# GRU, selective feed-forward layer, context mixture, and 64-expert top-8 routed layer

A Trainium2 kernel in raw Bass, and a series of changes to it. Each change is traced through the code, then its result is given.

The kernel runs five stages over 4 sequences of 512 tokens: a GRU into `hist`, a feed-forward layer whose output replaces the selected tokens, a context mixture of one shared and two chosen experts per batch, routing tables with a shared expert, and 64 routed experts. State stays in SBUF as `xT` and `hist`, with features on partitions; matmuls write the eight PSUM banks, and ScalarE and VectorE evacuate them. Each stage opens one `nc.Block` with a program for each engine that it uses, and explicit semaphores order the engines inside it. The expert stage streams weights through a four-slot ring in `arena`, gathers token rows by indirect DMA, and adds weighted results into `out` by accumulating indirect DMA.

## The inputs

The reference program's inputs, by name, type and shape:

~~~text
x: float32 [4, 512, 256]
cond_1024: float32 [4, 256]
L0_cond_W_z: float32 [256, 256]
L0_cond_U_z: float32 [256, 256]
L0_cond_C_z: float32 [256, 256]
L0_cond_b_z: float32 [256]
L0_cond_W_r: float32 [256, 256]
L0_cond_U_r: float32 [256, 256]
L0_cond_C_r: float32 [256, 256]
L0_cond_b_r: float32 [256]
L0_cond_W: float32 [256, 256]
L0_cond_U: float32 [256, 256]
L0_cond_C: float32 [256, 256]
L0_cond_b: float32 [256]
L0_ffn_w_r: float32 [256, 1]
L0_ffn_b_r: float32 [1]
L0_ffn_W1: float32 [256, 1024]
L0_ffn_b1: float32 [1024]
L0_ffn_W2: float32 [1024, 256]
L0_ffn_b2: float32 [256]
L1_cond_gate_w: float32 [768, 4]
L1_cond_gate_b: float32 [4]
L1_cond_time_w: float32 [256, 8]
L1_cond_time_b: float32 [8]
L1_cond_ew1: float32 [4, 256, 1024]
L1_cond_eb1: float32 [4, 1024]
L1_cond_ew2: float32 [4, 1024, 256]
L1_cond_eb2: float32 [4, 256]
L1_cond_sw1: float32 [256, 1024]
L1_cond_sb1: float32 [1024]
L1_cond_sw2: float32 [1024, 256]
L1_cond_sb2: float32 [256]
L1_ffn_wg: float32 [64, 256]
L1_ffn_shared_w1: float32 [1536, 256]
L1_ffn_shared_w2: float32 [256, 768]
L1_ffn_expert_w1: float32 [64, 1536, 256]
L1_ffn_expert_w2: float32 [64, 256, 768]
~~~

## The kernel

This version passes the check below. Parts that the changes do not touch are left out, as marked.

~~~python
from contextlib import ExitStack
import numpy as np
import concourse.bass as bass
from concourse import mybir
F32 = mybir.dt.float32
BF16 = mybir.dt.bfloat16
F16 = mybir.dt.float16
U32 = mybir.dt.uint32
ALU = mybir.AluOpType
ACT = mybir.ActivationFunctionType
AX = mybir.AxisListType
P = 128
B, S, D = 4, 512, 256
KD = D // P
T = B * S
HID = 1024
KH = HID // P
GATES = 3
PARTS = 3
SEG = 16
SELECT = S // 2
NE0, TOP0 = 4, 2
REGIONS = ((0, 170), (170, 340), (340, 512))
NE, TOPK, FFN, CAP = 64, 8, 768, 160
KF = FFN // P
TILES = T // P
HALF = TILES // 2
ROW = D + NE
CAPS = ((0, P), (P, CAP))
WROW = KD * 2 * FFN + KF * D
ROUNDS = CAP // 8
RING = 4
EPS = float(np.finfo(np.float32).eps)
def program(nc, A, out):
    with ExitStack() as ctx:
        def sb(name, shape, dt=F32):
            return ctx.enter_context(nc.sbuf_tensor(name, shape, dt))
        def sem(name):
            return ctx.enter_context(nc.semaphore(name))
        bank = [ctx.enter_context(nc.psum_tensor(f"bank{i}", [P, 512], F32)) for i in range(8)]
        ctx_rows = nc.dram_tensor("ctx_rows", [T + CAP, ROW], F32, kind="Internal").ap()
        xT = sb("xT", [P, KD, B, S + SEG])
        hist = sb("hist", [P, KD, B, S])
        ident = sb("ident", [P, P])
        ones = sb("ones", [P, P])
        ones_bf = sb("ones_bf", [P, P], BF16)
        condT = sb("condT", [P, KD, B])
        slot_row = sb("slot_row", [P, 2])
        arena = sb("arena", [P, RING * WROW])
        def cut(at, *shape):
            n = int(np.prod(shape))
            v = arena[:, at:at + n]
            if len(shape) == 2:
                v = v.rearrange("p (a b) -> p a b", a=shape[0])
            return v
        s_x = sem("x_loaded")
        s_const = sem("const_loaded")
        gru(nc, sb, sem, A, bank, xT, hist, ident, ones, ones_bf, condT, slot_row, s_x, s_const)
        layer0_ffn(nc, sb, sem, A, bank, xT, hist, ident, ones_bf, cut)
        layer1_context(nc, sb, sem, A, bank, xT, hist, ident, ones, condT, cut)
        tables = routing(nc, sb, sem, A, bank, xT, hist, ident, ones, slot_row, cut, ctx_rows, out)
        experts(nc, sb, sem, A, bank, ident, arena, ctx_rows, out, *tables)
def gru(nc, sb, sem, A, bank, xT, hist, ident, ones, ones_bf, condT, slot_row, s_x, s_const):
    with ExitStack() as own:
        def t(name, shape, dt=F32):
            return own.enter_context(nc.sbuf_tensor(name, shape, dt))
        U = t("U", [P, GATES, KD, D])
        rest = t("rest", [P, GATES, KD, D])
        Us = t("Us", [P, GATES, PARTS, KD, D], BF16)
        W = t("W", [P, GATES, KD, D])
        C = t("C", [P, GATES, KD, D])
        bias = t("bias", [1, GATES, D])
        vb = t("vb", [B, GATES, D])
        which = t("which", [B, SEG * B])
        ring = t("ring", [P, 2 * SEG + 1, KD * B])
# ... lines 76 to 96 left out
        PART_OF = ((0, 1, 2), (0, 1))
        pre = [[bank[2 * g + q][:, 0:SEG * KD * B].rearrange("p (t m b) -> p t m b", t=SEG, m=KD)
                for q in range(2)] for g in range(GATES)]
        with nc.Block() as block:
            @block.sync
            def _(sp):
                for g, (_w, u, c, b) in enumerate(names):
                    sp.dma_start(U[:, g], A["L0_cond_" + u].rearrange("(k p) e -> p k e", p=P)).then_inc(s_w, 16)
                    sp.dma_start(C[:, g], A["L0_cond_" + c].rearrange("(k p) e -> p k e", p=P)).then_inc(s_w, 16)
                    sp.dma_start(W[:, g], A["L0_cond_" + _w].rearrange("(k p) e -> p k e", p=P)).then_inc(s_w, 16)
                    sp.dma_start(bias[:, g, :], A["L0_cond_" + b].rearrange("(a e) -> a e", a=1)).then_inc(s_w, 16)
                sp.dma_start(condT[:], A["condT"].rearrange("(k p) b -> p k b", p=P)).then_inc(s_w, 16)
                sp.dma_start(which[:], A["which"]).then_inc(s_w, 16)
            @block.scalar
            def _(act):
                for k in range(KD):
                    act.dma_start(xT[:, k, :, 0:S],
                                  A["xT"][k * P:(k + 1) * P, :].rearrange("p (b s) -> p b s", b=B)).then_inc(s_x, 16)
                act.dma_start(ident[:], A["ident"]).then_inc(s_const, 16)
                act.dma_start(slot_row[:], A["slot_row"]).then_inc(s_const, 16)
                act.wait_ge(s_v, 1)
                nc.scalar.activation(vb[:, 0:2].rearrange("p g e -> p (g e)"), bank[6][0:B, :], ACT.Copy)
                nc.scalar.activation(vb[:, 2], bank[7][0:B, 0:D], ACT.Copy).then_inc(s_vb, 1)
                with act.Fori(0, S // (2 * SEG)) as i:
                    n = i * (2 * SEG)
                    for j in range(2 * SEG):
                        q, jj = j // SEG, j % SEG
                        act.wait_ge(s_rp, n + (j + 1))
                        nc.scalar.activation(r[:], pre[0][q][:, jj].rearrange("p m b -> p (m b)"), ACT.Sigmoid).then_inc(s_r, 1)
                        act.wait_ge(s_zp, n + (j + 1))
                        nc.scalar.activation(z[:], pre[1][q][:, jj].rearrange("p m b -> p (m b)"), ACT.Sigmoid).then_inc(s_z, 1)
                        act.wait_ge(s_cp, n + (j + 1))
                        nc.scalar.activation(cand[:], pre[2][q][:, jj].rearrange("p m b -> p (m b)"), ACT.Tanh).then_inc(s_c, 1)
            @block.gpsimd
            def _(pool):
                nc.gpsimd.memset(xT[:, :, :, S:S + SEG], 0.0).then_inc(s_one, 1)
                nc.gpsimd.memset(ones[:], 1.0).then_inc(s_one, 1)
                nc.gpsimd.memset(ones_bf[:], 1.0).then_inc(s_one, 1)
                pool.sem_inc(s_hist, 2)
                with pool.Fori(0, S // (2 * SEG)) as i:
                    n = i * (2 * SEG)
                    for q in range(2):
                        pool.wait_ge(s_h, n + (q * SEG + SEG + 1))
                        nc.gpsimd.tensor_copy(
                            hist[:, :, :, bass.ds(n + q * SEG, SEG)].rearrange("p k b t -> p (k b) t"),
                            ring[:, 1 + q * SEG:1 + q * SEG + SEG, :].rearrange("p t c -> p c t")).then_inc(s_hist, 1)
            @block.vector
            def _(dve):
# ... lines 145 to 154 left out
                nc.vector.memset(h_part[:, 1], 0.0).then_inc(s_hlo, 1)
                dve.sem_inc(s_carry, 1)
                with dve.Fori(0, S // (2 * SEG)) as i:
                    n = i * (2 * SEG)
                    dve.wait_ge(s_carry, i + 1)
# ... lines 160 to 182 left out
                    nc.vector.tensor_copy(ring[:, 0], ring[:, 2 * SEG]).then_inc(s_carry, 1)
            @block.tensor
            def _(pe):
                pe.wait_ge(s_w, 16 * 14)
                pe.wait_ge(s_one, 3)
                for g in range(GATES):
                    o = bank[6][0:B, g * D:(g + 1) * D] if g < 2 else bank[7][0:B, 0:D]
                    for k in range(KD):
                        nc.tensor.matmul(o, condT[:, k], C[:, g, k], start=(k == 0), stop=False)
                    last = nc.tensor.matmul(o, ones[0:1, 0:B], bias[:, g], start=False, stop=True)
                last.then_inc(s_v, 1)
                pe.wait_ge(s_vb, 1)
                pe.wait_ge(s_x, 32)
                pe.wait_ge(s_const, 32)
                def input_terms(q, t0):
                    for g in range(GATES):
                        for m in range(KD):
                            o = pre[g][q][:, :, m, :]
                            cols = slice(m * P, (m + 1) * P)
                            for k in range(KD):
                                yield lambda o=o, g=g, k=k, m=m, cols=cols: nc.tensor.matmul(
                                    o, W[:, g, k, cols], xT[:, k, :, bass.ds(t0, SEG)].rearrange("p b t -> p t b"),
                                    start=(m == 0 and k == 0), stop=False, skip_group_check=True)
                            yield lambda o=o, g=g, cols=cols: nc.tensor.matmul(
                                o, vb[:, g, cols], which[:], start=False, stop=False, skip_group_check=True)
                def recur(g, q, jj, x, part):
                    for m in range(KD):
                        for k in range(KD):
                            for p in PART_OF[part]:
                                last = nc.tensor.matmul(pre[g][q][:, jj, m, :], Us[:, g, p, k, m * P:(m + 1) * P],
                                                        x[:, part, k * B:(k + 1) * B],
                                                        start=False, stop=False, skip_group_check=True)
                    return last
                for f in input_terms(0, 0):
                    f()
                pe.wait_ge(s_split, 4)
                with pe.Fori(0, S // (2 * SEG)) as i:
                    n = i * (2 * SEG)
                    for q in range(2):
# ... lines 222 to 236 left out
def layer0_ffn(nc, sb, sem, A, bank, xT, hist, ident, ones_bf, cut):
    with ExitStack() as own:
        def t(name, shape, dt=F32):
            return own.enter_context(nc.sbuf_tensor(name, shape, dt))
        W1 = cut(0, KD, HID)
        W2 = cut(KD * HID, KH, D)
        wr = t("wr", [P, KD])
        wr_rep = t("wr_rep", [P, KD, P])
        br = t("br", [P, 1])
        b1 = t("b1", [P, KH])
        b2 = t("b2", [P, KD])
        ws = t("ws", [P, S])
        wcol = t("wcol", [P, S // P])
        ge = t("ge", [P, S // P, S], BF16)
        mask = t("mask", [P, S], U32)
        hid = t("hid", [P, KH, S])
        blk = t("blk", [P, KD, S])
        sel = t("sel", [P, KD, S])
        s_w = sem("ffn_weights_loaded")
        s_rep = sem("router_weights_spread")
        s_sp, s_s = sem("scores_pre"), sem("scores_done")
        s_tp, s_t = sem("scores_turned"), sem("score_cols")
        s_ge, s_cnt, s_m = sem("compared"), sem("counted"), sem("mask_done")
        s_fp, s_f = sem("hidden_pre"), sem("hidden_done")
        s_dp, s_d = sem("block_pre"), sem("block_done")
        s_sel, s_y = sem("selected"), sem("layer0_done")
        s_pass = sem("ffn_waits_passed")
        with nc.Block() as block:
            @block.sync
            def _(sp):
                sp.dma_start(wr[:], A["L0_ffn_w_r"]).then_inc(s_w, 16)
                sp.dma_start(br[:], A["L0_ffn_b_r"].rearrange("(a o) -> a o", a=1).to_broadcast([P, 1])).then_inc(s_w, 16)
                sp.dma_start(b1[:], A["L0_ffn_b1"]).then_inc(s_w, 16)
                sp.dma_start(b2[:], A["L0_ffn_b2"]).then_inc(s_w, 16)
                sp.dma_start(W1, A["L0_ffn_W1"].rearrange("(k p) f -> p k f", p=P)).then_inc(s_w, 16)
                sp.dma_start(W2, A["L0_ffn_W2"].rearrange("(f p) d -> p f d", p=P)).then_inc(s_w, 16)
            @block.tensor
            def _(pe):
                pe.wait_ge(s_w, 96)
                pe.wait_ge(s_rep, KD)
                with pe.Fori(0, B) as b:
                    def state(k):
                        return hist[:, k, bass.ds(b, 1), :].rearrange("p b t -> p (b t)")
                    for k in range(KD):
                        last = nc.tensor.matmul(bank[0][:], wr_rep[:, k], state(k), start=(k == 0), stop=(k == KD - 1))
                    last.then_inc(s_sp, 1)
                    for f in range(KH):
                        if f >= 2:
                            pe.wait_ge(s_f, b * KH + (f - 1))
                        for k in range(KD):
                            last = nc.tensor.matmul(bank[3 + f % 2][:], W1[:, k, f * P:(f + 1) * P], state(k),
                                                    start=(k == 0), stop=(k == KD - 1))
                        last.then_inc(s_fp, 1)
                        if f == 1:
                            pe.wait_ge(s_s, b + 1)
                            for j in range(S // P):
                                last = nc.tensor.transpose(bank[1][:, j * P:(j + 1) * P], ws[:, j * P:(j + 1) * P], ident[:])
                            last.then_inc(s_tp, 1)
                        if f == 5:
                            pe.wait_ge(s_ge, b + 1)
                            for j in range(S // P):
                                last = nc.tensor.matmul(bank[2][:], ones_bf[:], ge[:, j], start=(j == 0), stop=(j == S // P - 1))
                            last.then_inc(s_cnt, 1)
                    for d in range(KD):
                        for f in range(KH):
                            if d == 0:
                                pe.wait_ge(s_f, b * KH + (f + 1))
                            last = nc.tensor.matmul(bank[5 + d][:], W2[:, f, d * P:(d + 1) * P], hid[:, f],
                                                    start=(f == 0), stop=(f == KH - 1))
                        last.then_inc(s_dp, 1)
            @block.scalar
            def _(act):
                act.wait_ge(s_w, 96)
                with act.Fori(0, B) as b:
                    act.wait_ge(s_sp, b + 1)
                    nc.scalar.activation(ws[:], bank[0][:], ACT.Identity, bias=br[:, 0:1]).then_inc(s_s, 1)
                    for f in range(KH):
                        act.wait_ge(s_fp, b * KH + (f + 1))
                        nc.scalar.activation(hid[:, f], bank[3 + f % 2][:], ACT.Gelu, bias=b1[:, f:f + 1]).then_inc(s_f, 1)
                    for d in range(KD):
                        act.wait_ge(s_dp, b * KD + (d + 1))
                        nc.scalar.activation(blk[:, d], bank[5 + d][:], ACT.Identity, bias=b2[:, d:d + 1]).then_inc(s_d, 1)
            @block.vector
            def _(dve):
                dve.wait_ge(s_w, 96)
                for k in range(KD):
                    nc.vector.tensor_copy(wr_rep[:, k], wr[:, k:k + 1].to_broadcast([P, P])).then_inc(s_rep, 1)
                with dve.Fori(0, B) as b:
                    dve.wait_ge(s_tp, b + 1)
                    nc.vector.tensor_copy(wcol[:], bank[1][:].rearrange("p (j c) -> p j c", c=P)[:, :, 0]).then_inc(s_t, 1)
                    dve.wait_ge(s_t, b + 1)
                    dve.wait_ge(s_s, b + 1)
                    for j in range(S // P):
                        last = nc.vector.tensor_scalar(ge[:, j], ws[:], wcol[:, j:j + 1], None, ALU.is_le)
                    last.then_inc(s_ge, 1)
                    dve.wait_ge(s_cnt, b + 1)
                    nc.vector.tensor_scalar(mask[:], bank[2][:], float(SELECT - 1), None, ALU.is_le).then_inc(s_m, 1)
                    dve.wait_ge(s_m, b + 1)
                    for d in range(KD):
                        h = hist[:, d, bass.ds(b, 1), :].rearrange("p b t -> p (b t)")
                        x = xT[:, d, bass.ds(b, 1), 0:S].rearrange("p b t -> p (b t)")
                        nc.vector.tensor_copy(sel[:, d], h).then_inc(s_sel, 1)
                        dve.wait_ge(s_sel, (b * KD + d) * 2 + 1)
                        dve.wait_ge(s_d, b * KD + (d + 1))
                        dve.sem_inc(s_pass, 1)
                        nc.vector.copy_predicated(sel[:, d], mask[:], blk[:, d]).then_inc(s_sel, 1)
                        dve.wait_ge(s_sel, (b * KD + d) * 2 + 2)
                        nc.vector.tensor_tensor(x, x, sel[:, d], ALU.add).then_inc(s_y, 1)
def layer1_context(nc, sb, sem, A, bank, xT, hist, ident, ones, condT, cut):
    with ExitStack() as own:
        def t(name, shape, dt=F32):
            return own.enter_context(nc.sbuf_tensor(name, shape, dt))
        FF = KD * HID + KH * D
        w1 = [cut(u * FF, KD, HID) for u in range(1 + TOP0)]
        w2 = [cut(u * FF + KD * HID, KH, D) for u in range(1 + TOP0)]
        b1 = t("eb1", [P, 1 + TOP0, KH])
        b2 = t("eb2", [P, 1 + TOP0, KD])
        hid = t("ehid", [P, KH, S])
        tmp = t("etmp", [P, KD, S])
        sums = t("sums", [P, 3, KD, B])
# ... lines 357 to 384 left out
        UN = 1 + TOP0
        with nc.Block() as block:
            @block.sync
            def _(sp):
                sp.dma_start(gw[:], A["L1_cond_gate_w"].rearrange("(c p) e -> p c e", p=P)).then_inc(s_w, 16)
                sp.dma_start(gb[:], A["L1_cond_gate_b"].rearrange("(a e) -> a e", a=1)).then_inc(s_w, 16)
                sp.dma_start(tw[:], A["L1_cond_time_w"].rearrange("(k p) e -> p k e", p=P)).then_inc(s_w, 16)
                sp.dma_start(tb[:], A["L1_cond_time_b"].rearrange("(a e) -> a e", a=1)).then_inc(s_w, 16)
                sp.dma_start(w1[0], A["L1_cond_sw1"].rearrange("(k p) f -> p k f", p=P)).then_inc(s_sw, 16)
                sp.dma_start(w2[0], A["L1_cond_sw2"].rearrange("(f p) d -> p f d", p=P)).then_inc(s_sw, 16)
                sp.dma_start(b1[:, 0], A["L1_cond_sb1"]).then_inc(s_sw, 16)
                sp.dma_start(b2[:, 0], A["L1_cond_sb2"]).then_inc(s_sw, 16)
                sp.wait_ge(s_idx, 1)
                for b in range(B):
                    for k in range(TOP0):
                        e = sp.value_load(idx[b:b + 1, k:k + 1], min_val=0, max_val=NE0 - 1)
                        u = 1 + k
                        if b:
                            sp.wait_ge(s_d, ((b - 1) * UN + u + 1) * KD)
                        one = bass.ds(e, 1)
                        sp.dma_start(w1[u], A["L1_cond_ew1"][one].rearrange("o (k p) f -> p (o k) f", p=P)).then_inc(s_ew[k], 16)
                        sp.dma_start(w2[u], A["L1_cond_ew2"][one].rearrange("o (f p) d -> p (o f) d", p=P)).then_inc(s_ew[k], 16)
                        sp.dma_start(b1[:, u], A["L1_cond_eb1"][one].rearrange("o p f -> p (o f)")).then_inc(s_ew[k], 16)
                        sp.dma_start(b2[:, u], A["L1_cond_eb2"][one].rearrange("o p k -> p (o k)")).then_inc(s_ew[k], 16)
# ... lines 409 to 447 left out
            def _(act):
                nc.scalar.activation(silu_c[:], condT[:], ACT.Silu).then_inc(s_silu, 1)
                act.wait_ge(s_g, 6)
                nc.scalar.activation(lg[:, 2], lg[:, 1], ACT.Exp, bias=sm[:, 0:1], accum_out=sm[:, 1:2]).then_inc(s_ex, 1)
                act.wait_ge(s_sw, 64)
                with act.Fori(0, B) as b:
                    for u in range(UN):
                        if u:
                            act.wait_ge(s_ew[u - 1], b * 64 + 64)
                        for f in range(KH):
                            act.wait_ge(s_fp, b * UN * KH + (u * KH + f + 1))
                            nc.scalar.activation(hid[:, f], bank[3 + f % 2][:], ACT.Gelu_apprx_tanh,
                                                 bias=b1[:, u, f:f + 1]).then_inc(s_f, 1)
                        for d in range(KD):
                            act.wait_ge(s_dp, b * UN * KD + (u * KD + d + 1))
                            o = tmp[:, d] if u else hist[:, d, bass.ds(b, 1), :].rearrange("p b t -> p (b t)")
                            if u:
                                act.wait_ge(s_add, b * TOP0 * KD + ((u - 1) * KD + d + 1))
                            nc.scalar.activation(o, bank[5 + d][:], ACT.Identity, bias=b2[:, u, d:d + 1]).then_inc(s_d, 1)
            @block.vector
            def _(dve):
                dve.sem_inc(s_add, KD)
                g = [0]
                def chain(ins):
                    g[0] += 1
                    ins.then_inc(s_g, 1)
                    dve.wait_ge(s_g, g[0])
# ... lines 475 to 489 left out
                nc.vector.memset(score[:], -1.0)
                nc.vector.tensor_tensor(lg[:, 1], lg[:, 0], mod[:, NE0:], ALU.add).then_inc(s_gin, 1)
                dve.wait_ge(s_gin, 2)
                nc.vector.tensor_reduce(sm[:, 0:1], lg[:, 1], AX.X, ALU.max, negate=True).then_inc(s_g, 1)
# ... lines 494 to 517 left out
                with dve.Fori(0, B) as b:
                    for k in range(TOP0):
                        for d in range(KD):
# ... lines 521 to 523 left out
                            for i, (a, z) in enumerate(REGIONS):
                                acc = hist[:, d, bass.ds(b, 1), a:z].rearrange("p b t -> p (b t)")
                                last = nc.vector.scalar_tensor_tensor(
                                    out=acc, in0=tmp[:, d, a:z], scalar=coef[:, bass.ds(b, 1), k, i:i + 1].rearrange("p b i -> p (b i)"),
                                    in1=acc, op0=ALU.mult, op1=ALU.add)
                            last.then_inc(s_add, 1)
                dve.wait_ge(s_add, KD + B * TOP0 * KD)
def routing(nc, sb, sem, A, bank, xT, hist, ident, ones, slot_row, cut, ctx_rows, out):
    tok = [sb(f"tok{c}", [b - a, NE], U32) for c, (a, b) in enumerate(CAPS)]
    with ExitStack() as own:
        def t(name, shape, dt=F32):
            return own.enter_context(nc.sbuf_tensor(name, shape, dt))
        TH = T // 2
        sw1 = cut(0, KD, 2 * FFN)
        sw2 = cut(KD * 2 * FFN, KF, D)
        at = KD * 2 * FFN + KF * D
        rows = cut(at, TILES, ROW)
        at += TILES * ROW
        act_f = cut(at, KF, S)
        at += KF * S
# ... lines 544 to 546 left out
        wg = t("wg", [P, KD, NE])
        gates = t("gates", [P, TILES, NE])
        left = t("left", [P, TILES, NE])
        top8 = t("top8", [P, TILES, TOPK])
        st = t("st", [P, 4, TILES])
        cum = t("cum", [P, TH])
        vrev = t("vrev", [P, TH])
# ... lines 554 to 556 left out
        slots = t("slots", [P, 4, NE])
        orow = t("orow", [P, 2, D])
        s_w, s_wg = sem("shared_w_loaded"), sem("router_loaded")
        s_lp, s_c, s_ex = sem("logits_pre"), sem("route_chain"), sem("route_exp")
        s_mt, s_off = sem("mask_turned"), sem("offset_pre")
        s_ot = sem("order_turned")
        s_rt, s_rc = sem("rows_turned"), sem("rows_copied")
        s_dense, s_rows = sem("dense_done"), sem("rows_stored")
        s_z = sem("spare_zero")
        s_up, s_lin, s_act = sem("up_pre"), sem("lin_copied"), sem("gated")
        s_silu = sem("silu_done")
        s_dp, s_base = sem("shared_pre"), sem("base_done")
        s_bt, s_bc = sem("base_turned"), sem("base_copied")
        s_out = [sem(f"base_stored{q}") for q in range(2)]
        s_sum = sem("base_summed")
        def tile_of(i):
            return (i % 2) * HALF + i // 2
        with nc.Block() as block:
            @block.sync
            def _(sp):
                sp.dma_start(wg[:], A["wgT"].rearrange("(k p) e -> p k e", p=P)).then_inc(s_wg, 16)
                sp.dma_start(vrev[:], A["vrev"]).then_inc(s_wg, 16)
                sp.dma_start(shift[:], A["shift"]).then_inc(s_wg, 16)
                sp.dma_start(sw1, A["sw1T"].rearrange("(k p) f -> p k f", p=P)).then_inc(s_w, 16)
                sp.dma_start(sw2, A["sw2T"].rearrange("(f p) d -> p f d", p=P)).then_inc(s_w, 16)
                sp.wait_ge(s_z, 1)
                for a, z in CAPS:
                    sp.dma_start(ctx_rows[T + a:T + z, :], cum[0:z - a, 0:ROW]).then_inc(s_rows, 16)
                    sp.dma_start(out[T + a:T + z, :], cum[0:z - a, 0:D]).then_inc(s_rows, 16)
                sp.wait_ge(s_rows, 64)
                sp.sem_inc(s_z, 1)
                sp.wait_ge(s_rc, TILES)
                sp.wait_ge(s_dense, 1)
                v = ctx_rows[0:T, :].rearrange("(h j p) c -> p j h c", h=2, p=P)
                r4 = rows.rearrange("p (j h) c -> p j h c", h=2)
                for h in range(2):
                    sp.dma_start(v[:, :, h], r4[:, :, h]).then_inc(s_rows, 16)
                for i in range(TILES):
                    sp.wait_ge(s_bc, i + 1)
                    sp.dma_start(out[i * P:(i + 1) * P, :], orow[:, i % 2]).then_inc(s_out[i % 2], 16)
                sp.wait_ge(s_rows, 96)
                for q in range(2):
                    sp.wait_ge(s_out[q], 8 * TILES)
            @block.tensor
            def _(pe):
                pe.wait_ge(s_wg, 48)
                for i in range(TILES):
                    c = tile_of(i)
                    b, o = c * P // S, c * P % S
                    for k in range(KD):
                        last = nc.tensor.matmul(bank[i // 8][:, (i % 8) * NE:(i % 8 + 1) * NE], hist[:, k, b, o:o + P], wg[:, k],
                                                start=(k == 0), stop=(k == KD - 1))
                last.then_inc(s_lp, 1)
                for i in range(TILES):
                    c = tile_of(i)
                    b, o = c * P // S, c * P % S
                    if i >= 2:
                        pe.wait_ge(s_rc, i - 1)
                    for k in range(KD):
                        last = nc.tensor.transpose(bank[2 + i % 2][:, k * P:(k + 1) * P], hist[:, k, b, o:o + P], ident[:])
                    last.then_inc(s_rt, 1)
                pe.wait_ge(s_w, 32)
                for b in range(B):
# ... lines 620 to 625 left out
                    for f in range(KF):
# ... lines 627 to 630 left out
                        for s_, bk in ((0, 4), (1, 5)):
                            for k in range(KD):
                                last = nc.tensor.matmul(bank[bk][:], sw1[:, k, s_ * FFN + f * P:s_ * FFN + (f + 1) * P],
                                                        hist[:, k, b], start=(k == 0), stop=(k == KD - 1))
                            last.then_inc(s_up, 1)
                    for d in range(KD):
# ... lines 637 to 644 left out
                    if b == 1:
                        pe.wait_ge(s_off, 1)
                        nc.tensor.matmul(bank[2][:, 0:1], shift[:], cum[:, TH - 1:TH], start=True, stop=True).then_inc(s_off, 1)
                for i in range(TILES):
                    b, o = i * P // S, i * P % S
                    if i == 0:
                        pe.wait_ge(s_rc, TILES)
                    if i % (S // P) == 0:
                        pe.wait_ge(s_sum, b + 1)
                    if i >= 2:
                        pe.wait_ge(s_bc, i - 1)
                    for k in range(KD):
                        last = nc.tensor.transpose(bank[4 + i % 2][:, k * P:(k + 1) * P], xT[:, k, b, o:o + P], ident[:])
                    last.then_inc(s_bt, 1)
                pe.wait_ge(s_ot, 1)
                nc.tensor.transpose(bank[0][:, 0:P], order[:, 1, 0:P], ident[:])
                nc.tensor.transpose(bank[1][0:CAP - P, 0:P], order[:, 1, P:CAP], ident[:]).then_inc(s_ot, 1)
            @block.scalar
            def _(act):
                act.wait_ge(s_c, 2)
                nc.scalar.activation(gates[:].rearrange("p t e -> p (t e)"), left[:].rearrange("p t e -> p (t e)"), ACT.Exp).then_inc(s_ex, 1)
                for i in range(TILES):
                    act.wait_ge(s_rt, i + 1)
                    nc.scalar.activation(rows[:, i, 0:D], bank[2 + i % 2][:, 0:D], ACT.Copy).then_inc(s_rc, 1)
                for b in range(B):
                    for f in range(KF):
                        n = b * KF + f
                        act.wait_ge(s_up, 2 * n + 1)
                        if n >= 2:
                            act.wait_ge(s_act, n - 1)
                        nc.scalar.activation(lin[:, n % 2], bank[4][:], ACT.Copy).then_inc(s_lin, 1)
                        act.wait_ge(s_up, 2 * n + 2)
                        nc.scalar.activation(act_f[:, f], bank[5][:], ACT.Silu).then_inc(s_silu, 1)
                    for d in range(KD):
                        act.wait_ge(s_dp, b * KD + d + 1)
                        act.wait_ge(s_act, (b + 1) * KF)
                        nc.scalar.activation(hist[:, d, b], bank[6 + d][:], ACT.Copy).then_inc(s_base, 1)
                for i in range(TILES):
                    act.wait_ge(s_bt, i + 1)
                    if i >= 2:
                        act.wait_ge(s_out[i % 2], 16 * (i // 2))
                    nc.scalar.activation(orow[:, i % 2], bank[4 + i % 2][:, 0:D], ACT.Copy).then_inc(s_bc, 1)
            @block.gpsimd
            def _(pool):
                nc.gpsimd.memset(cum[:, 0:ROW], 0.0).then_inc(s_z, 1)
                for b in range(B):
                    for f in range(KF):
                        n = b * KF + f
                        pool.wait_ge(s_silu, n + 1)
                        pool.wait_ge(s_lin, n + 1)
                        nc.gpsimd.tensor_tensor(act_f[:, f], act_f[:, f], lin[:, n % 2], ALU.mult).then_inc(s_act, 1)
                    pool.wait_ge(s_base, (b + 1) * KD)
                    nc.gpsimd.tensor_tensor(xT[:, :, b, 0:S], xT[:, :, b, 0:S], hist[:, :, b], ALU.add).then_inc(s_sum, 1)
            @block.vector
            def _(dve):
                g = [0]
                def chain(ins):
                    g[0] += 1
                    ins.then_inc(s_c, 1)
                    dve.wait_ge(s_c, g[0])
                def spread(col):
                    return st[:, col, :].unsqueeze(2).to_broadcast([P, TILES, NE])
                dve.wait_ge(s_lp, 1)
                for i in range(2):
# ... lines 709 to 714 left out
                dve.wait_ge(s_ex, 1)
                chain(nc.vector.tensor_reduce(st[:, 1], gates[:], AX.X, ALU.add))
                chain(nc.vector.reciprocal(st[:, 2], st[:, 1]))
                chain(nc.vector.tensor_tensor(gates[:], gates[:], spread(2), ALU.mult))
                for i in range(TILES):
                    last = nc.vector.max(top8[:, i], gates[:, i])
                chain(last)
                for i in range(TILES):
                    last = nc.vector.match_replace(left[:, i], top8[:, i], gates[:, i], -1.0)
                chain(last)
                nc.vector.tensor_reduce(st[:, 0], top8[:], AX.X, ALU.add)
                chain(nc.vector.tensor_scalar(left[:], left[:], 0.0, None, ALU.is_lt))
                chain(nc.vector.tensor_scalar(st[:, 1], st[:, 0], EPS, None, ALU.max))
# ... lines 728 to 735 left out
                chain(nc.vector.tensor_tensor_scan(cum[:], ones[:, 0:1].to_broadcast([P, TH]), maskT, 0.0, ALU.mult, ALU.add))
                dve.sem_inc(s_off, 1)
                dve.wait_ge(s_off, 2)
                chain(nc.vector.tensor_copy(before[:], bank[2][:, 0:1]))
                chain(nc.vector.tensor_scalar(cum[:], cum[:], before[:, 0:1], float(CAP), ALU.add, ALU.is_le))
                chain(nc.vector.tensor_tensor(cum[:], cum[:], maskT, ALU.mult))
                chain(nc.vector.tensor_tensor(cum[:], cum[:], vrev[:], ALU.mult))
# ... lines 743 to 747 left out
                chain(nc.vector.tensor_copy(order[NE:P, 1, :], order[NE:P, 0, ::-1]))
                dve.sem_inc(s_ot, 1)
                dve.wait_ge(s_ot, 2)
                for c, (a, z) in enumerate(CAPS):
# ... lines 752 to 754 left out
                    chain(nc.vector.tensor_scalar(slots[0:n, 2], slots[0:n, 1], 0.0, None, ALU.is_equal))
                    chain(nc.vector.tensor_scalar(slots[0:n, 1], slots[0:n, 1], -1.0, float(T), ALU.mult, ALU.add))
                    chain(nc.vector.tensor_scalar(slots[0:n, 2], slots[0:n, 2], slot_row[0:n, c:c + 1], None, ALU.mult))
                    chain(nc.vector.tensor_tensor(tok[c][:], slots[0:n, 1], slots[0:n, 2], ALU.add))
    return (tok,)
def experts(nc, sb, sem, A, bank, ident, arena, ctx_rows, out, tok):
    UP = KD * 2 * FFN
    w1 = [arena[:, i * WROW:i * WROW + UP].rearrange("p (k f) -> p k f", k=KD) for i in range(RING)]
    w2 = [arena[:, i * WROW + UP:(i + 1) * WROW].rearrange("p (f d) -> p f d", f=KF) for i in range(RING)]
    with ExitStack() as own:
        def t(name, shape, dt=F32):
            return own.enter_context(nc.sbuf_tensor(name, shape, dt))
        got = [[t(f"got{q}{c}", [z - a, ROW]) for c, (a, z) in enumerate(CAPS)] for q in range(RING)]
        idx = [[t(f"row{q}{c}", [z - a, 1], U32) for c, (a, z) in enumerate(CAPS)] for q in range(RING)]
        xe = [t(f"xe{q}", [P, KD, CAP]) for q in range(2)]
        gate = t("gate_f", [P, 2, CAP])
        mid = [t(f"mid{q}", [P, KF, CAP]) for q in range(2)]
        ye = [t(f"ye{q}", [P, KD, CAP]) for q in range(2)]
        res = [[t(f"res{q}{c}", [z - a, D]) for c, (a, z) in enumerate(CAPS)] for q in range(2)]
        s_w = [sem(f"weights{q}") for q in range(RING)]
        s_got = [sem(f"gathered{q}") for q in range(RING)]
        s_idx = sem("rows_named")
        s_pass = sem("waits_passed")
        s_xt, s_xe = sem("tokens_turned"), sem("tokens_copied")
        s_up, s_silu, s_mid = sem("pair_pre"), sem("pair_silu"), sem("pair_done")
        s_y, s_ye = sem("down_pre"), sem("down_copied")
        s_yt, s_res, s_add = sem("down_turned"), sem("weighted"), sem("added")
        def wait(eng, s, n):
            if not isinstance(n, int) or n > 0:
                eng.wait_ge(s, n)
        def run(eng, body):
            for u in range(RING):
                body(u, u)
            with eng.Fori(1, NE // RING - 1) as i:
                for u in range(RING):
                    body(i * RING + u, u)
            for u in range(RING):
                body(NE - RING + u, u)
        def first(e):
            return isinstance(e, int) and e == 0
        def past(e, n):
            return isinstance(e, int) and e + n >= NE
        def uses(e, u):
            return e - u + RING
        with nc.Block() as block:
            @block.sync
            def _(sp):
                def load(e, u):
                    wait(sp, s_y, e - RING + 1)
                    src = A["ew"][e] if isinstance(e, int) else A["ew"][bass.ds(e, 1)].rearrange("o p n -> p (o n)")
                    sp.dma_start(arena[:, u * WROW:(u + 1) * WROW], src).then_inc(s_w[u], 16)
                run(sp, load)
            @block.gpsimd
            def _(pool):
                def gather(e, u):
                    for c in range(2):
                        nc.gpsimd.tensor_copy(idx[u][c][:], tok[c][:, e:e + 1] if isinstance(e, int) else tok[c][:, bass.ds(e, 1)])\
                            .then_inc(s_idx, 1)
                    pool.wait_ge(s_idx, e * 2 + 2)
                    pool.sem_inc(s_pass, 1)
                    for c in range(2):
                        nc.gpsimd.indirect_dma_start(
                            out=got[u][c][:], out_offset=None, in_=ctx_rows[:, :],
                            in_offset=bass.IndirectOffsetOnAxis(ap=idx[u][c][:, 0:1], axis=0)).then_inc(s_got[u], 16)
                def add(e, u):
                    pool.wait_ge(s_res, e + 1)
                    wait(pool, s_add, e * 32)
                    pool.sem_inc(s_pass, 1)
                    for c in range(2):
                        nc.gpsimd.indirect_dma_start(
                            out=out[:, :], out_offset=bass.IndirectOffsetOnAxis(ap=idx[u][c][:, 0:1], axis=0),
                            in_=res[u % 2][c][:], in_offset=None, compute_op=ALU.add).then_inc(s_add, 16)
                def body(e, u):
                    if not first(e):
                        add(e - 1, (u - 1) % RING)
                    if not past(e, 2):
                        wait(pool, s_add, (e - 1) * 32)
                        gather(e + 2, (u + 2) % RING)
                gather(0, 0)
                gather(1, 1)
                run(pool, body)
                add(NE - 1, RING - 1)
                pool.wait_ge(s_add, NE * 32)
            @block.tensor
            def _(pe):
                def turn_in(e, u):
# ... lines 841 to 854 left out
                def body(e, u):
# ... lines 856 to 869 left out
                    for d in range(KD):
                        for f in range(KF):
                            if d == 0:
                                pe.wait_ge(s_mid, e * KF + (f + 1))
                            last = nc.tensor.matmul(bank[4 + u % 2][:, d * CAP:(d + 1) * CAP], w2[u][:, f, d * P:(d + 1) * P], mid[u % 2][:, f],
                                                    start=(f == 0), stop=(f == KF - 1))
                    last.then_inc(s_y, 1)
                turn_in(0, 0)
                run(pe, body)
                turn_out(NE - 1, RING - 1)
            @block.scalar
            def _(act):
                def copy_in(e, u):
                    act.wait_ge(s_xt, e + 1)
                    nc.scalar.activation(xe[u % 2][:].rearrange("p k t -> p (k t)"), bank[7][:, 0:KD * CAP], ACT.Copy).then_inc(s_xe, 1)
                def body(e, u):
                    for f in range(KF):
                        act.wait_ge(s_up, e * KF + (f + 1))
                        wait(act, s_mid, e * KF + (f - 1))
                        nc.scalar.activation(gate[:, f % 2], bank[f % 3][:, CAP:2 * CAP], ACT.Silu).then_inc(s_silu, 1)
                    if not past(e, 1):
                        copy_in(e + 1, (u + 1) % RING)
                    act.wait_ge(s_y, e + 1)
                    nc.scalar.activation(ye[u % 2][:].rearrange("p k t -> p (k t)"), bank[4 + u % 2][:, 0:KD * CAP], ACT.Copy).then_inc(s_ye, 1)
                copy_in(0, 0)
                run(act, body)
            @block.vector
            def _(dve):
                def weigh(e, u):
                    dve.wait_ge(s_yt, e + 1)
                    wait(dve, s_add, e * 32 - 32)
                    dve.wait_ge(s_got[u], uses(e, u) * (32 // RING))
                    for c, (a, z) in enumerate(CAPS):
                        col = got[u][c][:, D + e:D + e + 1] if isinstance(e, int) else got[u][c][:, bass.ds(e + D, 1)]
                        last = nc.vector.tensor_scalar(res[u % 2][c][:], bank[6][0:z - a, c * D:(c + 1) * D], col, None, ALU.mult)
                    last.then_inc(s_res, 1)
                def body(e, u):
                    for f in range(KF):
                        dve.wait_ge(s_silu, e * KF + (f + 1))
                        nc.vector.tensor_tensor(mid[u % 2][:, f], bank[f % 3][:, 0:CAP], gate[:, f % 2], ALU.mult).then_inc(s_mid, 1)
                    if not first(e):
                        weigh(e - 1, (u - 1) % RING)
                run(dve, body)
                weigh(NE - 1, RING - 1)
def _layout(inputs):
    def f(name):
        return np.asarray(inputs[name])
# ... lines 917 to 930 left out
    a["which"] = np.tile(np.eye(B, dtype=np.float32), (1, SEG))
# ... lines 932 to 936 left out
def kernel(**inputs):
# ... lines 938 to 941 left out
    A = {k[3:]: nc.dram_tensor(k, v.shape, mybir.dt.from_np(v.dtype), kind="ExternalInput").ap() for k, v in arrays.items()}
    out = nc.dram_tensor("out_rows", (T + CAP, D), F32, kind="ExternalOutput").ap()
# ... lines 944 to 947 left out
~~~

## The check

Each version is built for the chip and then run in the instruction-level simulator with its race detector on. The run must end, and the outputs must be finite and agree with the reference within bounds. A version can fail by a data race (a PSUM bank conflict among them), a semaphore race, a deadlock, NaN or inf, wrong values, a read of memory that it has not written, or a refusal by the build. The simulator fills memory that was never written with NaN and refuses most reads of bytes that still belong to an earlier tile.

## Change 1, to the kernel above

~~~diff
--- before.py
+++ after.py
@@ -31,7 +31,7 @@
 ROUNDS = CAP // 8
 RING = 4
 EPS = float(np.finfo(np.float32).eps)
-def program(nc, A, out):
+def program(nc, A, out, stop=9):
     with ExitStack() as ctx:
         def sb(name, shape, dt=F32):
             return ctx.enter_context(nc.sbuf_tensor(name, shape, dt))
@@ -251,7 +251,6 @@
         mask = t("mask", [P, S], U32)
         hid = t("hid", [P, KH, S])
         blk = t("blk", [P, KD, S])
-        sel = t("sel", [P, KD, S])
         s_w = sem("ffn_weights_loaded")
         s_rep = sem("router_weights_spread")
         s_sp, s_s = sem("scores_pre"), sem("scores_done")
@@ -335,13 +334,10 @@
                     for d in range(KD):
                         h = hist[:, d, bass.ds(b, 1), :].rearrange("p b t -> p (b t)")
                         x = xT[:, d, bass.ds(b, 1), 0:S].rearrange("p b t -> p (b t)")
-                        nc.vector.tensor_copy(sel[:, d], h).then_inc(s_sel, 1)
-                        dve.wait_ge(s_sel, (b * KD + d) * 2 + 1)
                         dve.wait_ge(s_d, b * KD + (d + 1))
-                        dve.sem_inc(s_pass, 1)
-                        nc.vector.copy_predicated(sel[:, d], mask[:], blk[:, d]).then_inc(s_sel, 1)
-                        dve.wait_ge(s_sel, (b * KD + d) * 2 + 2)
-                        nc.vector.tensor_tensor(x, x, sel[:, d], ALU.add).then_inc(s_y, 1)
+                        nc.vector.copy_predicated(h, mask[:], blk[:, d]).then_inc(s_sel, 1)
+                        dve.wait_ge(s_sel, b * KD + (d + 1))
+                        nc.vector.tensor_tensor(x, x, h, ALU.add).then_inc(s_y, 1)
 def layer1_context(nc, sb, sem, A, bank, xT, hist, ident, ones, condT, cut):
     with ExitStack() as own:
         def t(name, shape, dt=F32):
~~~

The change drops the `sel` buffer from `layer0_ffn`, so that `copy_predicated` writes `blk` into `hist` in place and `hist` is added to `xT`, with `s_sel` counted once per step, and gives `program` a `stop` parameter. Two things are to be checked: whether every matmul that reads a slice of `hist` has finished before `copy_predicated` overwrites it, and whether each `s_sel` wait matches the increments made by then.

TensorE reads batch `b` of `hist` through `state(k)`: two matmuls into `bank[0]`, then two `W1` matmuls for each of `KH` = 8 values of `f`, each pair raising `s_fp`. The Gelu for `f` waits for `s_fp` at `b * KH + (f + 1)` and raises `s_f`. The `W2` matmuls for `d == 0` wait for `s_f` up to `b * KH + 8` before `s_dp` rises, and the activation that raises `s_d` waits for `s_dp`.

`copy_predicated(h, mask[:], blk[:, d])` follows `dve.wait_ge(s_d, b * KD + (d + 1))`. The Trainium skill's TensorE page has MATMULs complete in program order, so all 18 reads of the batch have ended. Other batches occupy other bytes.

`s_sel` now gains one per step. The `b * KD + d` earlier steps plus this one give `b * KD + (d + 1)`, the value waited for, so the add reads `h` after the predicated write. Unselected elements keep the GRU state and selected ones hold `blk`, the same values that `sel` carried. `hist` now keeps these values after the stage; in `layer1_context` ScalarE rewrites every batch and `d` of `hist` from `bank[5 + d]` at `u` = 0.

Verdict: it passes the check.

Result: the version passed the check.

## Change 2, on top of change 1

This one passes the check and is taken as given; later changes start from it.

~~~diff
--- before.py
+++ after.py
@@ -259,7 +259,6 @@
         s_fp, s_f = sem("hidden_pre"), sem("hidden_done")
         s_dp, s_d = sem("block_pre"), sem("block_done")
         s_sel, s_y = sem("selected"), sem("layer0_done")
-        s_pass = sem("ffn_waits_passed")
         with nc.Block() as block:
             @block.sync
             def _(sp):
@@ -770,7 +769,6 @@
         s_w = [sem(f"weights{q}") for q in range(RING)]
         s_got = [sem(f"gathered{q}") for q in range(RING)]
         s_idx = sem("rows_named")
-        s_pass = sem("waits_passed")
         s_xt, s_xe = sem("tokens_turned"), sem("tokens_copied")
         s_up, s_silu, s_mid = sem("pair_pre"), sem("pair_silu"), sem("pair_done")
         s_y, s_ye = sem("down_pre"), sem("down_copied")
@@ -807,7 +805,6 @@
                         nc.gpsimd.tensor_copy(idx[u][c][:], tok[c][:, e:e + 1] if isinstance(e, int) else tok[c][:, bass.ds(e, 1)])\
                             .then_inc(s_idx, 1)
                     pool.wait_ge(s_idx, e * 2 + 2)
-                    pool.sem_inc(s_pass, 1)
                     for c in range(2):
                         nc.gpsimd.indirect_dma_start(
                             out=got[u][c][:], out_offset=None, in_=ctx_rows[:, :],
@@ -815,7 +812,6 @@
                 def add(e, u):
                     pool.wait_ge(s_res, e + 1)
                     wait(pool, s_add, e * 32)
-                    pool.sem_inc(s_pass, 1)
                     for c in range(2):
                         nc.gpsimd.indirect_dma_start(
                             out=out[:, :], out_offset=bass.IndirectOffsetOnAxis(ap=idx[u][c][:, 0:1], axis=0),
~~~

## Change 3, on top of change 2

~~~diff
--- before.py
+++ after.py
@@ -56,10 +56,24 @@
         s_x = sem("x_loaded")
         s_const = sem("const_loaded")
         gru(nc, sb, sem, A, bank, xT, hist, ident, ones, ones_bf, condT, slot_row, s_x, s_const)
+        if stop == 1:
+            return dump(nc, sem, out, hist[:])
         layer0_ffn(nc, sb, sem, A, bank, xT, hist, ident, ones_bf, cut)
+        if stop == 2:
+            return dump(nc, sem, out, xT[:, :, :, 0:S])
         layer1_context(nc, sb, sem, A, bank, xT, hist, ident, ones, condT, cut)
+        if stop == 3:
+            return dump(nc, sem, out, hist[:])
         tables = routing(nc, sb, sem, A, bank, xT, hist, ident, ones, slot_row, cut, ctx_rows, out)
         experts(nc, sb, sem, A, bank, ident, arena, ctx_rows, out, *tables)
+def dump(nc, sem, out, src):
+    s = sem("dumped")
+    with nc.Block() as block:
+        @block.sync
+        def _(sp):
+            v = out[0:T, :].rearrange("t d -> (t d)").rearrange("(p k b s) -> p k b s", p=P, k=KD, b=B)
+            sp.dma_start(v, src).then_inc(s, 16)
+            sp.wait_ge(s, 16)
 def gru(nc, sb, sem, A, bank, xT, hist, ident, ones, ones_bf, condT, slot_row, s_x, s_const):
     with ExitStack() as own:
         def t(name, shape, dt=F32):
@@ -561,8 +575,7 @@
         s_up, s_lin, s_act = sem("up_pre"), sem("lin_copied"), sem("gated")
         s_silu = sem("silu_done")
         s_dp, s_base = sem("shared_pre"), sem("base_done")
-        s_bt, s_bc = sem("base_turned"), sem("base_copied")
-        s_out = [sem(f"base_stored{q}") for q in range(2)]
+        s_bt, s_bc, s_out = sem("base_turned"), sem("base_copied"), sem("base_stored")
         s_sum = sem("base_summed")
         def tile_of(i):
             return (i % 2) * HALF + i // 2
@@ -588,10 +601,9 @@
                     sp.dma_start(v[:, :, h], r4[:, :, h]).then_inc(s_rows, 16)
                 for i in range(TILES):
                     sp.wait_ge(s_bc, i + 1)
-                    sp.dma_start(out[i * P:(i + 1) * P, :], orow[:, i % 2]).then_inc(s_out[i % 2], 16)
+                    sp.dma_start(out[i * P:(i + 1) * P, :], orow[:, i % 2]).then_inc(s_out, 16)
                 sp.wait_ge(s_rows, 96)
-                for q in range(2):
-                    sp.wait_ge(s_out[q], 8 * TILES)
+                sp.wait_ge(s_out, 16 * TILES)
             @block.tensor
             def _(pe):
                 pe.wait_ge(s_wg, 48)
@@ -677,7 +689,7 @@
                 for i in range(TILES):
                     act.wait_ge(s_bt, i + 1)
                     if i >= 2:
-                        act.wait_ge(s_out[i % 2], 16 * (i // 2))
+                        act.wait_ge(s_out, 16 * (i - 1))
                     nc.scalar.activation(orow[:, i % 2], bank[4 + i % 2][:, 0:D], ACT.Copy).then_inc(s_bc, 1)
             @block.gpsimd
             def _(pool):
~~~

The change adds `dump` with early returns on `stop`, and replaces the two `s_out` semaphores in `routing` by one, with its waits recounted. Two things are to be checked: whether `program` at the default `stop` still runs every stage and no `dump`, and whether `s_out` at `16 * (i - 1)` establishes that the store of tile `i - 2` has finished reading `orow[:, i % 2]` before the activation rewrites it.

The signature in the version it starts from is `def program(nc, A, out, stop=9)`. With 9, `stop == 1`, `stop == 2` and `stop == 3` are all false, so the five stages run in order and `dump` is never called.

In `routing`, ScalarE fills `orow[:, 0]` and `orow[:, 1]` for `i` = 0 and 1 with no wait on `s_out`. SP issues store 0 when `s_bc` reaches 1 and store 1 when it reaches 2; nothing holds store 1 until store 0 has landed. Both now raise the one `s_out`, each by 16. At `i` = 2 ScalarE waits for `16 * (2 - 1)` = 16 and then rewrites `orow[:, 0]`.

The Trainium skill's DMA page says that a 128-partition transfer uses 16 engines, each posting its own +1, and that two DMAs in flight on one semaphore fill each other's count. Eight engines finishing both stores give 16 while the other eight have yet to read store 0's rows. The wait on `base_stored` can thus be met by either store, and `orow[:, 0]` can be overwritten while it is still being read.

Verdict: it fails with a semaphore race.

Result: the version failed with a semaphore race.

~~~text
SemaphoreRace: Activation (I-4960) waits for semaphore $177 base_stored >= 16, which can be met by SP (I-4376) (incremented it to 16) and also by SP (I-4378) (incremented it to 32): on hardware the wait may pass after either.
~~~

## Change 4, on top of change 2

~~~diff
--- before.py
+++ after.py
@@ -56,10 +56,24 @@
         s_x = sem("x_loaded")
         s_const = sem("const_loaded")
         gru(nc, sb, sem, A, bank, xT, hist, ident, ones, ones_bf, condT, slot_row, s_x, s_const)
+        if stop == 1:
+            return dump(nc, sem, out, hist[:])
         layer0_ffn(nc, sb, sem, A, bank, xT, hist, ident, ones_bf, cut)
+        if stop == 2:
+            return dump(nc, sem, out, xT[:, :, :, 0:S])
         layer1_context(nc, sb, sem, A, bank, xT, hist, ident, ones, condT, cut)
+        if stop == 3:
+            return dump(nc, sem, out, hist)
         tables = routing(nc, sb, sem, A, bank, xT, hist, ident, ones, slot_row, cut, ctx_rows, out)
         experts(nc, sb, sem, A, bank, ident, arena, ctx_rows, out, *tables)
+def dump(nc, sem, out, src):
+    s = sem("dumped")
+    with nc.Block() as block:
+        @block.sync
+        def _(sp):
+            v = out[0:T, :].rearrange("t d -> (t d)").rearrange("(p k b s) -> p k b s", p=P, k=KD, b=B)
+            sp.dma_start(v, src).then_inc(s, 16)
+            sp.wait_ge(s, 16)
 def gru(nc, sb, sem, A, bank, xT, hist, ident, ones, ones_bf, condT, slot_row, s_x, s_const):
     with ExitStack() as own:
         def t(name, shape, dt=F32):
@@ -193,7 +207,6 @@
                 last.then_inc(s_v, 1)
                 pe.wait_ge(s_vb, 1)
                 pe.wait_ge(s_x, 32)
-                pe.wait_ge(s_const, 32)
                 def input_terms(q, t0):
                     for g in range(GATES):
                         for m in range(KD):
~~~

The change adds `dump` with early returns on `stop`, and removes the tensor engine's wait on `s_const` in `gru`. Two things are to be checked: whether every later read of `ident` and `slot_row` is still ordered after the DMA that loads it, and whether `program` at the default `stop` passes all three `dump` branches, including the one given `hist` unsliced, without taking them.

ScalarE issues the loads of `ident` and `slot_row` in `gru`, each raising `s_const` by 16, and goes on without waiting on `s_const`. The deleted `pe.wait_ge(s_const, 32)` tied TensorE to both. The remaining `pe.wait_ge(s_x, 32)` counts the `xT` loads, issued earlier on the same queue, and the Trainium skill's DMA page says completion is not FIFO per issuing engine.

In `layer0_ffn` at `f == 1`, TensorE waits for `s_s` and transposes `ws` with `ident[:]` into `bank[1]`. `s_s` follows `s_sp` and the weight loads in `s_w`, none of which counts the `ident` load, and `layer0_ffn` is not passed `s_const`. That read is unordered with the DMA write: a data race. VectorE's read of `slot_row` in `routing` loses the same ordering but comes later.

On a chip, the 64 KiB load would most likely land before the 512-step recurrence ends, so what breaks is the ordering that the detector demands. With `stop=9` no `dump` branch is taken, so the unsliced `hist` is never passed.

Verdict: it fails with a data race.

Result: the version failed with a data race.

~~~text
RaceCondition: Single-core race (core 0)
READ(ident) without proper synchronization with prior op WRITE(ident) that updates const_loaded to 16, but this READ only waited on const_loaded >= 0. The prior op is SDMA packets on HWDGE queue of Activation (qActDynamicHW) engines 0,1,2,3,4,5,6,7,8,9,10,11,12,13,14,15 (#2 on engine 0).
Prior Instruction I-70 : ACT DMACopy out=[dt.float32@ident_set:[[128, 128], [1, 128]]] in=[dt.float32@in_ident_set:[[128, 128], [1, 128]]] queue=qActDynamicHW mode=Copy oob_is_err=True cce_op=AluOpType.bypass single_packet=False ant_dge_precooked=True  update:S[const_loaded]+=16
[cut]
~~~
